# A change to a kernel

A Trainium2 kernel in raw Bass. Each change is traced through the code before it is run; then its result is given, and at the end why.

## The inputs

From the reference program:

~~~python
kernel_name = 'mk_xattn_seq_d1_seqx_r4_0bd340'
~~~

The reference program's inputs, by name, type and shape:

~~~text
x: float32 [8, 112, 256]
ctx_1024: float32 [8, 375, 256]
L0_xattn_W_qkv: float32 [768, 256]
L0_xattn_b_qkv: float32 [768]
L0_xattn_W_o: float32 [256, 256]
L0_xattn_b_o: float32 [256]
L0_xattn_ln_gamma: float32 [256]
L0_xattn_ln_beta: float32 [256]
~~~

## The kernel

This version passes the check below. Parts that the changes do not touch are left out, as marked.

~~~python
from contextlib import ExitStack
import numpy as np
import concourse.bass as bass
from concourse import mybir
F32 = mybir.dt.float32
F32R = mybir.dt.float32r
ACT = mybir.ActivationFunctionType
ALU = mybir.AluOpType
AX_X = mybir.AxisListType.X
B, Q, KV, D, H, DK = 8, 112, 375, 256, 16, 16
EPS = 1e-5
PART = 128
EC = D // PART
NC = 3
KC = KV // NC
KVP = KV + 1
NP = H // 2
NG = H // 4
UNITS = NG * NC
GB = 3
ROWS = 2
VW = DK + 1
SIDES = 2 * DK
KROW = NP * KVP
Q_STACKS = ((0, 1), (1, 3), (3, 6), (6, B))
NQ = len(Q_STACKS)
HP = NP // 2
SPREAD = PART // SIDES
PRODUCTS = ((0, 0), (0, 1), (1, 0))
AHEAD, V_AHEAD = 3, 2
VR = V_AHEAD + 1
PR = 3 * NC
MR = 3
U_OUT, U_OT, U_BIAS, U_Q, U_CONTEXT = 0, 6, 0, 11, 5
U_K = ((9, 11), (8, 10))
U_V = (2, 3, 4)
HALF = UNITS // 2
NORM_WITH = {3: 0, 4: 1, 5: 2, 6: 3, 7: 5}
U_MT = (8, 7, 6, 6, 6, 6, 5)
EARLY_HEADS = 16
EARLY_JOBS = {1: ("V", 1, 0), 3: ("V", 1, 1), 5: ("V", 1, 2), 8: ("MT", 0, 0), 11: ("K", 2, 0), 13: ("K", 2, 1)}
FIRST_JOBS = {1: (("MT", 0, 1),), 5: (("Q", 2, 0),), 6: (("Q", 2, 1),)}
# ... lines 43 to 64 left out
JOBS = (M0_JOBS, M1_JOBS, S0_JOBS, S1_JOBS)
HEADS = (2, 2, 2, 1, 2, 1, 1, 1, 2, 1, 1, 1)
FIRST_HEADS = ((2, 2, 2, 2, 2, 2, 2, 2, 1, 1, 1, 1), (2, 2, 2, 2, 2, 2, 1, 1, 1, 1, 1, 1))
MAX_HEADS = []
for _n in range(B * UNITS):
    _h = MAX_HEADS[-1].stop if MAX_HEADS else EARLY_HEADS
    _i, _u = divmod(_n, UNITS)
    MAX_HEADS.append(range(_h, min(B * H, _h + (FIRST_HEADS[_i] if _i < len(FIRST_HEADS) else HEADS)[_u])))
assert MAX_HEADS[-1].stop == B * H
def build(nc, x_nat, xT, ctxT, wT, woT, b_cols, bv_cols, b_o, gamma, beta, out):
    ctx = ExitStack()
    with ctx:
        def sb(name, shape, dt=F32):
            return ctx.enter_context(nc.sbuf_tensor(name, shape, dt))
        def sem(name):
            return ctx.enter_context(nc.semaphore(name))
        pw = sb("pw", [PART, PR * 4 * Q])
        w_raw = pw[:, 0:EC * 3 * D].rearrange("p (e n) -> p e n", e=EC)
        p_tile = pw[:, :].rearrange("p (r j q) -> p r j q", r=PR, j=4)
        w_hl = [sb(f"w_hl{s}", [PART, EC, 3 * D], F32R) for s in range(2)]
        wo = sb("wo", [PART, EC, D])
        x_space = sb("x_space", [PART, B * D])
        x_raw = x_space[:, 0:EC * B * Q].rearrange("p (e n) -> p e n", e=EC)
        xb = x_space[0:Q, :].rearrange("q (b d) -> q b d", b=B)
        k_stack = [sb(f"k_stack{i}", [PART, NP, KVP], F32R) for i in range(3)]
        c_raw = [sb(f"c_raw{i}", [PART, EC, KVP]) for i in range(2)]
        c_hl = [sb(f"c_hl{i}", [PART, 2, EC, KVP], F32R) for i in range(2)]
        k_hl = [sb(f"k_hl{i}", [PART, 2, 2, KVP], F32R) for i in range(2)]
        k_full = sb("k_full", [PART, 2, KVP])
        q_first = sb("q_first", [PART, 2, 2, 1, Q], F32R)
        q_hl = sb("q_hl", [PART, 2, 2, GB, Q], F32R)
        q_stack = [sb(f"q_stack{k}", [PART, 2, NP, b1 - b0, Q], F32R) for k, (b0, b1) in enumerate(Q_STACKS)]
        x_hl = (q_stack[3][:, :, :, :, :].rearrange("p s a b q -> p (s a b q)")[:, 0:2 * EC * B * Q]
                .rearrange("p (s e n) -> p s e n", s=2, e=EC))
        v_sb = [sb(f"v_sb{i}", [PART, NC, H, VW]) for i in range(VR)]
        ident = sb("ident", [PART, PART])
        bqk = sb("bqk", [PART, 4])
        bv = sb("bv", [PART, EC])
        bo_rows = sb("bo_rows", [Q, D])
        g_rows = sb("g_rows", [Q, D])
        be_rows = sb("be_rows", [Q, D])
        mx = [sb(f"mx{i}", [Q, 2, NP]) for i in range(2)]
        shift = [sb(f"shift{i}", [2 * NP, 2, Q], F32R) for i in range(2)]
        o_raw = [sb(f"o_raw{i}", [PART, NG * Q]) for i in range(2)]
        bv_rows = o_raw[1][:, 0:EC * Q].rearrange("p (e q) -> p e q", e=EC)
        shift_half = [sb(f"shift_half{t}", [NP, 2, Q], F32R) for t in range(2)]
        rden = sb("rden", [Q, H, 1])
        o_norm = [sb(f"o_norm{i}", [Q, H, DK]) for i in range(2)]
        o_normT = [sb(f"o_normT{i}", [PART, EC, Q]) for i in range(2)]
        z = [sb(f"z{i}", [Q, D]) for i in range(2)]
        stats = sb("stats", [Q, 6])
        mv = [sb(f"mv{i}", [Q, 2]) for i in range(2)]
        var_eps = sb("var_eps", [Q, 1])
        minus_half = sb("minus_half", [Q, 1])
        rstd = sb("rstd", [Q, 1])
        yo = [sb(f"yo{i}", [Q, D]) for i in range(2)]
        def bank(name):
            return ctx.enter_context(nc.psum_tensor(name, [PART, 512], F32))
        st_bank = [bank(f"st_bank{i}") for i in range(2)]
        mx_bank = [bank(f"mx_bank{i}") for i in range(MR)]
        pv_bank = bank("pv_bank")
        m_bank = [bank(f"m_bank{i}") for i in range(2)] + st_bank
        bqk_in, bv_in, wo_in, const_in, xb_in = sem("bqk_in"), sem("bv_in"), sem("wo_in"), sem("const_in"), [sem(f"xb_in{k}") for k in range(B // ROWS)]
        w_in = [sem(f"w_in{k}") for k in range(3)]
        x_in = [sem(f"x_in{g}") for g in range(NQ)]
        c_in = [sem(f"c_in{i}") for i in range(2)]
        q_in = [[sem(f"q_in{k}_{side}") for side in range(2)] for k in range(NQ)]
        k_in = [[sem(f"k_in{i}_{t}") for t in range(2)] for i in range(3)]
        shift_in = [sem(f"shift_in{i}") for i in range(2)]
        half_in = [sem(f"half_in{t}") for t in range(2)]
        stored = [sem(f"stored{i}") for i in range(2)]
        wk_hi, wk_lo, w_hi, w_lo, wv_lo, x_hi, x_lo = sem("wk_hi"), sem("wk_lo"), sem("w_hi"), sem("w_lo"), sem("wv_lo"), sem("x_hi"), sem("x_lo")
        c_hi, c_lo, c_pad = sem("c_hi"), sem("c_lo"), sem("c_pad")
        ident_clear, ident_ready = sem("ident_clear"), sem("ident_ready")
        pv_clear = sem("pv_clear")
        k_ones = [sem(f"k_ones{i}") for i in range(3)]
        q_clear = [sem(f"q_clear{k}") for k in range(NQ)]
        v_ones, bv_ready = sem("v_ones"), sem("bv_ready")
        m_full = [sem(f"m_full{i}") for i in range(len(JOBS))]
        q_hi, q_lo, k_hi, k_lo = sem("q_hi"), sem("q_lo"), sem("k_hi"), sem("k_lo")
        k_taken = sem("k_taken")
        v_ready = sem("v_ready")
        max_full, max_read = sem("max_full"), sem("max_read")
        shift_hi, shift_ready = sem("shift_hi"), sem("shift_ready")
        st_full, exp_done, pv_done = sem("st_full"), sem("exp_done"), sem("pv_done")
        o_raw_ready, rden_ready = sem("o_raw_ready"), sem("rden_ready")
        o_norm_ready, o_normT_ready = sem("o_norm_ready"), sem("o_normT_ready")
        bias_ready, xb_ready = sem("bias_ready"), sem("xb_ready")
        z_ready, stats_ready, mv_ready = sem("z_ready"), sem("stats_ready"), sem("mv_ready")
        half_ready, var_ready = sem("half_ready"), sem("var_ready")
        last_taken = [sem(f"last_taken{k}") for k in range(3)]
        last_norm, half_normT = sem("last_norm"), sem("half_normT")
        last_scaled, last_ready = sem("last_scaled"), sem("last_ready")
        rstd_ready, y_ready, y_scaled, yo_ready = sem("rstd_ready"), sem("y_ready"), sem("y_scaled"), sem("yo_ready")
        WIDE = UNITS * (B - 2) + 4
        LATE = WIDE + 2
        SINGLE = UNITS * (B - 2) + NC
        wide_ring = st_bank + mx_bank[0:2]
        LAST = (slice(0, 2), slice(2, 3), slice(3, 4))
        def pv_of(b, g):
            return pv_bank if b < B - 1 or g != NG // 2 else mx_bank[2]
        def take_last(copy, k):
            at = slice(LAST[k].start * Q, LAST[k].stop * Q)
            copy(o_raw[(B - 1) % 2][:, at], pv_of(B - 1, LAST[k].start)[:, at]).then_inc(last_taken[k], 1)
        def st_of(n):
            return st_bank[n % 2] if n < WIDE else wide_ring[(n - WIDE) % len(wide_ring)]
        WARM = 4
        def q_stack_of(b):
            return [b0 <= b < b1 for b0, b1 in Q_STACKS].index(True)
        def m_job(*job):
            m = [job in jobs for jobs in JOBS].index(True)
            return m, JOBS[m].index(job)
        last_read = {
            "Q": lambda k, t: (q_lo, 2 * k + t + 1),
            "K": lambda b, t: (k_lo, 2 * b + t + 1) if b < AHEAD else (k_taken, 2 * (b - AHEAD) + t + 1),
            "V": lambda b, n: (v_ready, 2 * b + n + 1),
            "BIAS": lambda: (bias_ready, 1),
            "MT": lambda b, *half: ((o_normT_ready, NORM_WITH[b] + 1) if b in NORM_WITH else
                                    (shift_ready, half[0] + 1 if b == 0 else b + 2)),
            "OT": lambda b: (o_norm_ready, b + 1),
            "ONT": lambda b: (o_normT_ready, b + 1),
            "OUT": lambda b: (z_ready, b + 1),
            "OT_LAST": lambda k: (last_norm, k + 1),
            "ONT_HALF": lambda k: (half_normT, k + 1),
        }
        def wait_full(eng, *job):
            m, n = m_job(*job)
            eng.wait_ge(m_full[m], n + 1)
            return m_bank[m]
        def q_pair(a):
            return 2 * (a % HP) + a // HP
        def q_parts(k):
            return q_first if k == 0 else q_hl
        def q_width(k):
            return (Q_STACKS[k][1] - Q_STACKS[k][0]) * Q
        def q_rows(k):
            return slice(Q_STACKS[k][0] * Q, Q_STACKS[k][1] * Q)
        def stack_q(queue, k, side):
            n = Q_STACKS[k][1] - Q_STACKS[k][0]
            queue.wait_ge(q_hi, 2 * k + 2)
            queue.wait_ge(q_lo, 2 * k + 2)
            queue.wait_ge(q_clear[k], 1)
            for slot, part in enumerate((0, 0, 1)):
                first = SPREAD * DK * side + slot
                to = q_stack[k][first:first + SPREAD * (DK - 1) + 1:SPREAD, side, :, :, :]
                at = 64 * side
                queue.dma_start(
                    to.rearrange("d a b q -> d a (b q)").bitcast(F32),
                    q_parts(k)[at:at + 64, part, :, 0:n, :].rearrange("r t b q -> r t (b q)").bitcast(F32)
                ).then_inc(q_in[k][side], 16)
        def stack_shift_half(queue, t, part):
            row = SPREAD * (part + 1) - 1
            to = q_stack[0][row:row + 1, :, :, 0, :].rearrange("p s a q -> p (s a) q")
            queue.dma_start(to[:, t:2 * NP:2, :].bitcast(F32),
                            shift_half[t][:, part, :].bitcast(F32)).then_inc(half_in[t], 16)
        block = ctx.enter_context(nc.Block())
        @block.sync
        def _(sp):
            wsrc = wT.rearrange("(e p) n -> p e n", p=PART)
            xsrc = xT.rearrange("(e p) n -> p e n", p=PART)
            csrc = ctxT.rearrange("(e p) b n -> p e b n", p=PART)
            def load_x(k):
                sp.dma_start(x_raw[:, :, q_rows(k)], xsrc[:, :, q_rows(k)]).then_inc(x_in[k], 16)
            def load_context(b):
                if b >= 2:
                    sp.wait_ge(c_lo, b - 1)
                sp.dma_start(c_raw[b % 2][:, :, 0:KV], csrc[:, :, b, :]).then_inc(c_in[b % 2], 16)
            def load_w(k):
                sp.dma_start(w_raw[:, :, k * D:(k + 1) * D], wsrc[:, :, k * D:(k + 1) * D]).then_inc(w_in[k], 16)
            load_context(0)
            load_x(0)
            load_w(0)
            load_w(2)
            load_x(1)
            load_context(1)
            load_x(2)
            load_x(3)
            load_context(2)
            def load_rows(part):
                if part == 0:
                    sp.wait_ge(x_lo, NQ)
                at = slice(ROWS * part, ROWS * (part + 1))
                sp.dma_start(xb[:, at, :], x_nat[at].rearrange("b q d -> q b d")).then_inc(xb_in[part], 16)
            def stack_k(b, t):
                sp.wait_ge(k_hi, 2 * b + t + 1)
                sp.wait_ge(k_lo, 2 * b + t + 1)
                if b >= 3:
                    sp.wait_ge(st_full, UNITS * (b - 2))
                else:
                    sp.wait_ge(k_ones[b], 1)
                for slot, part in enumerate((0, 1, 0)):
                    last = SPREAD * (SIDES - 1) + slot
# ... lines 257 to 260 left out
            def store(b):
                if b < B - 1:
                    sp.wait_ge(yo_ready, b + 1)
                else:
                    sp.wait_ge(last_ready, 1)
                sp.dma_start(out[b], yo[b % 2][:, :]).then_inc(stored[b % 2], 16)
            stack_k(0, 0)
            stack_q(sp, 0, 0)
            stack_k(0, 1)
            load_context(3)
            stack_q(sp, 1, 0)
            stack_k(1, 0)
            sp.wait_ge(shift_ready, 1)
            stack_shift_half(sp, 0, 1)
            stack_k(1, 1)
            for t in range(2):
                stack_k(2, t)
            load_context(4)
            def stack_shift(b):
                k = q_stack_of(b)
                to = q_stack[k][:, :, :, b - Q_STACKS[k][0], :].rearrange("p s a q -> p (s a) q")
                for part, ready in enumerate((shift_hi, shift_ready)):
                    sp.wait_ge(ready, b + 2)
                    row = SPREAD * (part + 1) - 1
                    sp.dma_start(to[row:row + 1, :, :].bitcast(F32),
                                 shift[b % 2][:, part, :].bitcast(F32)).then_inc(shift_in[b % 2], 16)
            for i in range(B):
                if 1 <= i < B - V_AHEAD:
                    for t in range(2):
                        stack_k(i + V_AHEAD, t)
                if i + AHEAD + 2 < B:
                    load_context(i + AHEAD + 2)
                if i + 1 < B:
                    stack_shift(i + 1)
                if i == 0:
                    stack_q(sp, 2, 0)
                if i == 3:
                    for side in range(2):
                        stack_q(sp, 3, side)
                if 1 <= i <= B // ROWS:
                    load_rows(i - 1)
                if i >= 3:
                    store(i - 3)
            for b in range(B - 3, B):
                store(b)
            for i in range(2):
                sp.wait_ge(stored[i], 16 * (B // 2))
        @block.gpsimd
        def _(pool):
            nc.gpsimd.memset(q_stack[0][:].bitcast(F32), 0.0).then_inc(q_clear[0], 1)
            nc.gpsimd.memset(k_stack[0][:].bitcast(F32), 1.0).then_inc(k_ones[0], 1)
            at = slice(2 * D, 3 * D)
            pool.wait_ge(w_hi, 2)
            pool.wait_ge(w_lo, 1)
            nc.gpsimd.tensor_tensor(w_hl[1][:, :, at], w_raw[:, :, at], w_hl[0][:, :, at].bitcast(F32),
                                    op=ALU.subtract).then_inc(wv_lo, 1)
            nc.gpsimd.memset(ident[:, :], 0.0).then_inc(ident_clear, 1)
            pool.wait_ge(ident_clear, 1)
            nc.gpsimd.affine_select(out=ident[:, :], in_=ident[:, :], compare_op=ALU.not_equal, fill=1.0,
                                    base=0, pattern=[[-1, PART]], channel_multiplier=1).then_inc(ident_ready, 1)
            nc.gpsimd.memset(minus_half[:, :], -0.5).then_inc(half_ready, 1)
            stack_q(pool, 0, 1)
            nc.gpsimd.memset(q_stack[1][:].bitcast(F32), 0.0).then_inc(q_clear[1], 1)
            stack_q(pool, 1, 1)
            def context_lo(b):
                pool.wait_ge(c_hi, b + 1)
                nc.gpsimd.tensor_tensor(c_hl[b % 2][:, 1, :, :], c_raw[b % 2][:, :, :],
                                        c_hl[b % 2][:, 0, :, :].bitcast(F32), op=ALU.subtract).then_inc(c_lo, 1)
            pool.wait_ge(c_lo, 2)
            context_lo(2)
            nc.gpsimd.memset(k_stack[2][:].bitcast(F32), 1.0).then_inc(k_ones[2], 1)
            pool.wait_ge(x_lo, 2)
            for k in range(2, NQ):
                pool.wait_ge(x_hi, k + 1)
                at = q_rows(k)
                nc.gpsimd.tensor_tensor(x_hl[:, 1, :, at], x_raw[:, :, at], x_hl[:, 0, :, at].bitcast(F32),
                                        op=ALU.subtract).then_inc(x_lo, 1)
            context_lo(3)
            nc.gpsimd.memset(q_stack[2][:].bitcast(F32), 0.0).then_inc(q_clear[2], 1)
            def clear_q():
                for t in range(2):
                    wait_full(pool, "Q", 3, t)
                for side in range(2):
                    for a in range(NP):
                        last = nc.gpsimd.memset(q_stack[3][:, side, a, :, :].bitcast(F32), 0.0)
                last.then_inc(q_clear[3], 1)
            def subtract_k(b, t):
                pool.wait_ge(k_hi, 2 * b + t + 1)
                nc.gpsimd.tensor_tensor(k_hl[b % 2][:, 1, t, :], k_full[:, t, :], k_hl[b % 2][:, 0, t, :].bitcast(F32),
                                        op=ALU.subtract).then_inc(k_lo, 1)
            def bias_into_x(part):
                pool.wait_ge(bias_ready, 1)
                pool.wait_ge(xb_in[part], 16)
                for b in range(ROWS * part, ROWS * (part + 1)):
                    nc.gpsimd.tensor_tensor(xb[:, b, :], xb[:, b, :], bo_rows[:, :], op=ALU.add).then_inc(xb_ready, 1)
            pool.wait_ge(half_ready, 1)
            def load_rest():
                pool.dma_start(bv[:], bv_cols).then_inc(bv_in, 16)
                pool.dma_start(wo[:], woT.rearrange("(e p) n -> p e n", p=PART)).then_inc(wo_in, 16)
                for tile, source in ((bo_rows, b_o), (g_rows, gamma), (be_rows, beta)):
                    pool.dma_start(tile[:], source.partition_broadcast(Q)).then_inc(const_in, 16)
            def inverse_deviation(b):
                pool.wait_ge(mv_ready, b + 1)
                if b < B - 1:
                    nc.gpsimd.tensor_scalar(var_eps[:, :], mv[b % 2][:, 1:2], EPS, None,
                                            op0=ALU.add).then_inc(var_ready, 1)
                pool.wait_ge(var_ready, b + 1)
                nc.gpsimd.tensor_tensor(rstd[:, :], var_eps[:, :], minus_half[:, :],
                                        op=ALU.pow).then_inc(rstd_ready, 1)
            def scale_rows(b):
                pool.wait_ge(rstd_ready, b + 1)
                if b >= 2:
                    pool.wait_ge(stored[b % 2], 16 * (b // 2))
                nc.gpsimd.tensor_scalar(yo[b % 2][:, :], z[b % 2][:, :], mv[b % 2][:, 0:1], rstd[:, 0:1],
                                        op0=ALU.subtract, op1=ALU.mult).then_inc(y_ready, 1)
                pool.wait_ge(y_ready, b + 1)
                nc.gpsimd.tensor_tensor(yo[b % 2][:, :], yo[b % 2][:, :], g_rows[:, :],
                                        op=ALU.mult).then_inc(y_scaled, 1)
                pool.wait_ge(y_scaled, b + 1)
                nc.gpsimd.tensor_tensor(yo[b % 2][:, :], yo[b % 2][:, :], be_rows[:, :],
                                        op=ALU.add).then_inc(yo_ready, 1)
            for i in range(B - V_AHEAD):
                if i == 3:
                    pool.wait_ge(const_in, 48)
                if i >= 3:
                    inverse_deviation(i - 3)
                    scale_rows(i - 3)
                if i == 1:
                    pool.wait_ge(st_full, UNITS + 4)
                    load_rest()
                if i + AHEAD + 1 < B:
                    context_lo(i + AHEAD + 1)
                if i == 0:
                    stack_q(pool, 2, 1)
                if i + AHEAD < B:
                    for t in range(2):
                        subtract_k(i + AHEAD, t)
                if 2 <= i < 2 + B // ROWS:
                    bias_into_x(i - 2)
                if i == 2:
                    clear_q()
            for b in range(B - V_AHEAD - 3, B - 1):
                inverse_deviation(b)
                scale_rows(b)
            inverse_deviation(B - 1)
        @block.scalar
        def _(act):
            wsrc = wT.rearrange("(e p) n -> p e n", p=PART)
            def load_w(k):
                act.dma_start(w_raw[:, :, k * D:(k + 1) * D], wsrc[:, :, k * D:(k + 1) * D]).then_inc(w_in[k], 16)
            load_w(1)
            act.dma_start(bqk[:, :], b_cols).then_inc(bqk_in, 16)
            def x_hi_part(k):
                act.wait_ge(x_in[k], 16)
                nc.scalar.copy(x_hl[:, 0, :, q_rows(k)], x_raw[:, :, q_rows(k)]).then_inc(x_hi, 1)
            def w_hi_part(k):
                act.wait_ge(w_in[k], 16)
                nc.scalar.copy(w_hl[0][:, :, k * D:(k + 1) * D], w_raw[:, :, k * D:(k + 1) * D]).then_inc(w_hi, 1)
            def context_hi(b):
                act.wait_ge(c_in[b % 2], 16 * (b // 2 + 1))
                if b < 2:
                    act.wait_ge(c_pad, b + 1)
                else:
                    wait_full(act, "V", b - 2, 1)
                nc.scalar.copy(c_hl[b % 2][:, 0, :, :], c_raw[b % 2][:, :, :]).then_inc(c_hi, 1)
            def q_hi_part(k, t):
                src = wait_full(act, "Q", k, t)
                if k >= 2:
                    for side in range(2):
                        act.wait_ge(q_in[k - 1][side], 48)
                n = Q_STACKS[k][1] - Q_STACKS[k][0]
                nc.scalar.activation(q_parts(k)[:, 0, t, 0:n, :],
                                     src[:, 0:q_width(k)].rearrange("p (b q) -> p b q", b=n),
                                     ACT.Identity,
                                     bias=bqk[:, t:t + 1]).then_inc(q_hi, 1)
            def k_hi_part(b, t):
                src = wait_full(act, "K", b, t)
                if b >= 2:
                    act.wait_ge(k_in[(b - 2) % 3][t], 48 * ((b - 2) // 3 + 1))
                nc.scalar.activation(k_hl[b % 2][:, 0, t, :], src[:, 0:KVP], ACT.Identity,
                                     bias=bqk[:, 2 + t:3 + t]).then_inc(k_hi, 1)
            def take_k(b, t):
                src = wait_full(act, "K", b, t)
                if b > AHEAD:
                    act.wait_ge(k_lo, 2 * (b - 1) + t + 1)
                nc.scalar.activation(k_full[:, t, :], src[:, 0:KVP], ACT.Identity,
                                     bias=bqk[:, 2 + t:3 + t]).then_inc(k_taken, 1)
                act.wait_ge(k_taken, 2 * (b - AHEAD) + t + 1)
                act.wait_ge(k_in[(b - 2) % 3][t], 48 * ((b - 2) // 3 + 1))
                nc.scalar.copy(k_hl[b % 2][:, 0, t, :], k_full[:, t, :]).then_inc(k_hi, 1)
            def v_part(b, n):
                src = wait_full(act, "V", b, n)
                if b >= VR:
                    act.wait_ge(pv_done, NG * (b - VR + 1))
                else:
                    act.wait_ge(v_ones, b + 1)
                c0, chunks = (0, 2) if n == 0 else (2, 1)
                nc.scalar.copy(v_sb[b % VR][0:KC, c0:c0 + chunks, :, 0:DK],
                               src[0:KC, 0:chunks * D].rearrange("p (c h d) -> p c h d", c=chunks, h=H)
                               ).then_inc(v_ready, 1)
            context_hi(0)
            x_hi_part(0)
            w_hi_part(0)
            w_hi_part(2)
# ... lines 465 to 490 left out
            def take_o(b):
                act.wait_ge(pv_done, NG * (b + 1))
                if b == 1:
                    wait_full(act, "BIAS")
                if b >= 2:
                    m, n = m_job("OT", b - 2)
                    act.wait_ge(m_full[m], n + 1)
                nc.scalar.copy(o_raw[b % 2][:, :], pv_bank[:, 0:NG * Q]).then_inc(o_raw_ready, 1)
            def take_first_half():
                act.wait_ge(pv_done, NG * (B - 1) + LAST[0].stop)
                wait_full(act, "OT", B - 3)
                take_last(nc.scalar.copy, 0)
            def take_half_t(k):
                src = wait_full(act, "ONT_HALF", k)
                nc.scalar.copy(o_normT[(B - 1) % 2][:, k, :], src[:, 0:Q]).then_inc(half_normT, 1)
            def take_o_norm_t(b, *job):
                src = wait_full(act, *job)
                if job[0] == "MT":
                    act.wait_ge(shift_ready, job[1] + 2)
                nc.scalar.copy(o_normT[b % 2][:, :, :],
                               src[:, 0:EC * Q].rearrange("p (k q) -> p k q", k=EC)).then_inc(o_normT_ready, 1)
            for i in range(B):
                for u in range(UNITS):
                    n = UNITS * i + u
                    act.wait_ge(st_full, n + 1)
                    if n >= PR:
                        act.wait_ge(pv_done, (n - PR) // NC + 1)
                    nc.scalar.activation(
                        p_tile[0:KC, n % PR, :, :],
# ... lines 520 to 535 left out
                    if u == U_CONTEXT and i + AHEAD + 1 < B:
                        context_hi(i + AHEAD + 1)
                    if i + 1 < B and u == min(U_MT[i] + 1, UNITS - 1):
                        if i + 1 in NORM_WITH:
                            take_o_norm_t(NORM_WITH[i + 1], "MT", i + 1)
# ... lines 541 to 551 left out
        def _(dve):
# ... lines 553 to 556 left out
            def x_lo_part(k):
                dve.wait_ge(x_hi, k + 1)
                at = q_rows(k)
                nc.vector.tensor_tensor(x_hl[:, 1, :, at], x_raw[:, :, at], x_hl[:, 0, :, at].bitcast(F32),
                                        op=ALU.subtract).then_inc(x_lo, 1)
            def wk_hi_part():
                dve.wait_ge(w_in[1], 16)
                nc.vector.tensor_copy(w_hl[0][:, :, D:2 * D], w_raw[:, :, D:2 * D]).then_inc(wk_hi, 1)
            def wk_lo_part(t):
                dve.wait_ge(wk_hi, 1)
                at = slice(D + t * PART, D + (t + 1) * PART)
                nc.vector.tensor_tensor(w_hl[1][:, :, at], w_raw[:, :, at], w_hl[0][:, :, at].bitcast(F32),
                                        op=ALU.subtract).then_inc(wk_lo, 1)
            def wq_lo_part():
                dve.wait_ge(w_hi, 1)
                nc.vector.tensor_tensor(w_hl[1][:, :, 0:D], w_raw[:, :, 0:D], w_hl[0][:, :, 0:D].bitcast(F32),
                                        op=ALU.subtract).then_inc(w_lo, 1)
            def context_lo(b):
                dve.wait_ge(c_hi, b + 1)
                nc.vector.tensor_tensor(c_hl[b % 2][:, 1, :, :], c_raw[b % 2][:, :, :],
                                        c_hl[b % 2][:, 0, :, :].bitcast(F32), op=ALU.subtract).then_inc(c_lo, 1)
            def q_lo_part(k, t):
                m, _ = m_job("Q", k, t)
                dve.wait_ge(q_hi, 2 * k + t + 1)
                n = Q_STACKS[k][1] - Q_STACKS[k][0]
                nc.vector.scalar_tensor_tensor(
                    out=q_parts(k)[:, 1, t, 0:n, :],
                    in0=m_bank[m][:, 0:q_width(k)].rearrange("p (b q) -> p b q", b=n),
                    scalar=bqk[:, t:t + 1], in1=q_parts(k)[:, 0, t, 0:n, :].bitcast(F32),
                    op0=ALU.add, op1=ALU.subtract).then_inc(q_lo, 1)
            def k_lo_part(b, t):
                m, _ = m_job("K", b, t)
                dve.wait_ge(k_hi, 2 * b + t + 1)
                nc.vector.scalar_tensor_tensor(
                    out=k_hl[b % 2][:, 1, t, :], in0=m_bank[m][:, 0:KVP], scalar=bqk[:, 2 + t:3 + t],
                    in1=k_hl[b % 2][:, 0, t, :].bitcast(F32), op0=ALU.add, op1=ALU.subtract).then_inc(k_lo, 1)
            def bias_rows():
                src = wait_full(dve, "BIAS")
                dve.wait_ge(const_in, 48)
                nc.vector.tensor_tensor(bo_rows[:, :], src[0:Q, 0:D], bo_rows[:, :], op=ALU.add).then_inc(bias_ready, 1)
            nc.vector.memset(k_stack[1][:].bitcast(F32), 1.0).then_inc(k_ones[1], 1)
            wk_hi_part()
# ... lines 599 to 615 left out
            def head_max(n):
                b, h = n // H, n % H
                dve.wait_ge(max_full, n + 1)
                nc.vector.tensor_reduce(mx[b % 2][:, h % 2, q_pair(h // 2):q_pair(h // 2) + 1], mx_bank[n % MR][0:Q, 0:KV],
                                        axis=AX_X, op=ALU.max, negate=True).then_inc(max_read, 1)
            def split_shift(src, to, n):
                nc.vector.tensor_copy(to[:, 0, :], src).then_inc(shift_hi, 1)
                dve.wait_ge(shift_hi, n)
                nc.vector.tensor_tensor(to[:, 1, :], src, to[:, 0, :].bitcast(F32), op=ALU.subtract).then_inc(shift_ready, 1)
            def take_shift_half(t):
                src = wait_full(dve, "MT", 0, t)
                split_shift(src[0:NP, 0:Q], shift_half[t], t + 1)
            def take_shift(b):
                src = wait_full(dve, "MT", b)
                if b >= 3:
                    dve.wait_ge(shift_in[b % 2], 32 * ((b - 1) // 2))
                split_shift(src[0:2 * NP, D:D + Q], shift[b % 2], b + 2)
            def normalise(b):
                src = wait_full(dve, "OT", b)[0:Q, :].rearrange("p (h c) -> p h c", h=H)
                nc.vector.reciprocal(rden[:, :, :], src[:, :, DK:VW]).then_inc(rden_ready, 1)
                dve.wait_ge(rden_ready, b + 1)
                nc.vector.tensor_tensor(o_norm[b % 2][:, :, :], src[:, :, 0:DK],
                                        rden[:, :, :].to_broadcast([Q, H, DK]), op=ALU.mult
                                        ).then_inc(o_norm_ready, 1)
            def layer_norm(b):
                src = wait_full(dve, "OUT", b)
                dve.wait_ge(xb_ready, b + 1)
                if b >= 2:
                    dve.wait_ge(y_ready, b - 1)
                nc.vector.tensor_tensor(z[b % 2][:, :], src[0:Q, D:2 * D], xb[:, b, :], op=ALU.add).then_inc(z_ready, 1)
                dve.wait_ge(z_ready, b + 1)
                nc.vector.bn_stats(stats[:, :], z[b % 2][:, :]).then_inc(stats_ready, 1)
                dve.wait_ge(stats_ready, b + 1)
                nc.vector.bn_aggr(mv[b % 2][:, :], stats[:, :]).then_inc(mv_ready, 1)
            def take_bv():
                dve.wait_ge(bv_in, 16)
                for e in range(EC):
                    last = nc.vector.tensor_copy(bv_rows[:, e, :], bv[:, e:e + 1].to_broadcast([PART, Q]))
                last.then_inc(bv_ready, 1)
            for n in range(EARLY_HEADS):
                head_max(n)
                if n == H // 2:
                    take_shift_half(0)
                    k_lo_part(1, 1)
                if n == 13:
                    k_lo_part(2, 0)
                if n == 15:
                    k_lo_part(2, 1)
            for i in range(B):
                for u in range(UNITS):
                    heads = MAX_HEADS[UNITS * i + u]
                    for n in heads[:1]:
                        head_max(n)
                    if u == 1 and i == 0:
                        take_shift_half(1)
                    if u in (6, 7) and i == 0:
                        q_lo_part(2, u - 6)
                    if u == U_Q and i in (1, 2):
                        q_lo_part(3, i - 1)
                    if u == 10 and i == 1:
                        take_bv()
                    if u == U_BIAS and i == 2:
                        bias_rows()
                    if u == U_OUT + 1 and i >= 3:
                        layer_norm(i - 3 if i < B - 1 else B - 3)
                    if i + 1 < B and u == U_MT[i]:
                        take_shift(i + 1)
                    if u == U_OT and 1 <= i <= 5:
                        normalise(i - 1)
                    if u == 4 and i == 6:
                        normalise(5)
                    if u == 5 and i == 6:
                        layer_norm(4)
                    if u == 4 and i == B - 1:
                        normalise(B - 2)
                    if u == 8 and i == B - 1:
                        layer_norm(B - 2)
                    if u == 8 and i == B - 2:
                        dve.wait_ge(max_read, B * H)
                        nc.vector.memset(mx_bank[2][:, :], 0.0).then_inc(pv_clear, 1)
                    for n in heads[1:]:
                        head_max(n)
            def normalise_last(k):
                g0, n = LAST[k].start, LAST[k].stop - LAST[k].start
                src = wait_full(dve, "OT_LAST", k)[0:Q, 0:n * PART].rearrange("p (h c) -> p h c", h=4 * n)
                at = slice(4 * g0, 4 * (g0 + n))
                nc.vector.reciprocal(rden[:, at, :], src[:, :, DK:VW]).then_inc(rden_ready, 1)
                dve.wait_ge(rden_ready, B + k)
                nc.vector.tensor_tensor(o_norm[(B - 1) % 2][:, at, :], src[:, :, 0:DK],
                                        rden[:, at, :].to_broadcast([Q, 4 * n, DK]), op=ALU.mult
                                        ).then_inc(last_norm, 1)
            dve.wait_ge(pv_done, NG * (B - 1) + LAST[1].stop)
            wait_full(dve, "OT", B - 3)
            take_last(nc.vector.tensor_copy, 1)
            for k in range(3):
                normalise_last(k)
            b = B - 1
            last = wait_full(dve, "OUT", b)[0:Q, D:2 * D]
            nc.vector.bn_stats(stats[:, :], last).then_inc(stats_ready, 1)
            dve.wait_ge(stats_ready, b + 1)
            dve.wait_ge(y_ready, b - 1)
            nc.vector.bn_aggr(mv[b % 2][:, :], stats[:, :]).then_inc(mv_ready, 1)
            dve.wait_ge(mv_ready, b + 1)
            dve.wait_ge(rstd_ready, b)
            nc.vector.tensor_scalar(var_eps[:, :], mv[b % 2][:, 1:2], EPS, None, op0=ALU.add).then_inc(var_ready, 1)
            dve.wait_ge(const_in, 48)
            dve.wait_ge(stored[b % 2], 16 * (b // 2))
            nc.vector.scalar_tensor_tensor(out=yo[b % 2][:, :], in0=last, scalar=mv[b % 2][:, 0:1],
                                           in1=g_rows[:, :], op0=ALU.subtract, op1=ALU.mult).then_inc(last_scaled, 1)
            dve.wait_ge(last_scaled, 1)
            dve.wait_ge(rstd_ready, B)
            nc.vector.scalar_tensor_tensor(out=yo[b % 2][:, :], in0=yo[b % 2][:, :], scalar=rstd[:, 0:1],
                                           in1=be_rows[:, :], op0=ALU.mult, op1=ALU.add).then_inc(last_ready, 1)
        @block.tensor
        def _(pe):
            def claim(*job):
                m, n = m_job(*job)
                if n >= 1:
                    kind, *at = JOBS[m][n - 1]
                    done, count = last_read[kind](*at)
                    pe.wait_ge(done, count)
                return m_bank[m], m_full[m]
            def project(dst, lhs, rhs, hi, rhs_lo, lhs_lo, products=PRODUCTS):
                for k, (a, c) in enumerate(products):
                    parts = (lhs_lo,) if a == 1 else (rhs_lo,) if c == 1 else hi
                    for semaphore, count in parts:
                        pe.wait_ge(semaphore, count)
                    for e in range(EC):
                        last = nc.tensor.matmul(dst, lhs(a, e), rhs(c, e), start=(k + e == 0),
                                                stop=(k == len(PRODUCTS) - 1 and e == EC - 1))
                return last
            def q_project(k, t):
                dst, full = claim("Q", k, t)
                project(dst[:, 0:q_width(k)], lambda a, e: w_hl[a][:, e, t * PART:(t + 1) * PART],
                        lambda a, e: x_hl[:, a, e, q_rows(k)],
                        ((x_hi, k + 1), (w_hi, 1)), (x_lo, k + 1), (w_lo, 1)).then_inc(full, 1)
            def k_project(b, t):
                dst, full = claim("K", b, t)
                project(dst[:, 0:KVP], lambda a, e: w_hl[a][:, e, D + t * PART:D + (t + 1) * PART],
                        lambda a, e: c_hl[b % 2][:, a, e, :],
                        ((c_hi, b + 1), (wk_hi, 1)), (c_lo, b + 1), (wk_lo, 2)).then_inc(full, 1)
            def k_project_first():
                dst = [claim("K", 0, t) for t in range(2)]
                parts = (((c_hi, 1), (wk_hi, 1)), ((c_lo, 1),), ())
                for k, (a, c) in enumerate(PRODUCTS):
                    for semaphore, count in parts[k]:
                        pe.wait_ge(semaphore, count)
                    for t in range(2):
                        if a == 1:
                            pe.wait_ge(wk_lo, t + 1)
                        at = slice(D + t * PART, D + (t + 1) * PART)
                        for e in range(EC):
                            last = nc.tensor.matmul(dst[t][0][:, 0:KVP], w_hl[a][:, e, at], c_hl[0][:, c, e, :],
                                                    start=(k + e == 0), stop=(a == 1 and e == EC - 1))
                        if a == 1:
                            last.then_inc(dst[t][1], 1)
            def v_project(b, c):
                if c != 1:
                    claim("V", b, c // 2)
                m, _ = m_job("V", b, c // 2)
                last = project(m_bank[m][0:KC, (c % 2) * D:(c % 2 + 1) * D],
                               lambda a, e: c_hl[b % 2][:, a, e, c * KC:(c + 1) * KC],
                               lambda a, e: w_hl[a][:, e, 2 * D:3 * D],
                               ((c_hi, b + 1), (w_hi, 2)), (wv_lo, 1), (c_lo, b + 1), products=((0, 0), (1, 0), (0, 1)))
                if c != 0:
                    last.then_inc(m_full[m], 1)
            def scores_for_max(n):
                b, h = n // H, n % H
                if h % (H // 2) == 0:
                    pe.wait_ge(k_in[b % 3][h // (H // 2)], 48 * (b // 3 + 1))
                k = q_stack_of(b)
                if h < 2 and b == Q_STACKS[k][0]:
                    pe.wait_ge(q_in[k][h], 48)
                if n >= MR:
                    pe.wait_ge(max_read, n - MR + 1)
                side = h % 2
                nc.tensor.matmul(mx_bank[n % MR][0:Q, 0:KVP],
                                 q_stack[k][:, side, q_pair(h // 2), b - Q_STACKS[k][0], :],
                                 k_stack[b % 3][:, h // 2, :], start=True, stop=True).then_inc(max_full, 1)
            def transpose_max_half(t):
                dst, full = claim("MT", 0, t)
                pe.wait_ge(max_read, H // 2 * (t + 1))
                nc.tensor.transpose(dst[0:NP, 0:Q], mx[0][:, :, :].rearrange("q s a -> q (s a)")[:, t:2 * NP:2],
                                    ident[0:Q, 0:Q]).then_inc(full, 1)
            def transpose_max(b):
                dst, full = claim("MT", b)
                pe.wait_ge(max_read, H * (b + 1))
                if b in NORM_WITH:
                    norm_columns(dst, NORM_WITH[b])
                nc.tensor.transpose(dst[0:2 * NP, D:D + Q], mx[b % 2][:, :, :].rearrange("q s a -> q (s a)"),
                                    ident[0:Q, 0:Q]).then_inc(full, 1)
            def shifted_scores(i, u):
                n, g, c = UNITS * i + u, u // NC, u % NC
                qk = q_stack_of(i)
                if i == 0 and u % HALF == 0:
                    pe.wait_ge(half_in[u // HALF], 32)
                if i >= 1 and u == 0:
                    pe.wait_ge(shift_in[i % 2], 32 * ((i + 1) // 2))
                if n < WIDE + 2:
                    if n >= 2:
# ... lines 816 to 824 left out
                last.then_inc(st_full, 1)
            def values(b, g, chunks=range(NC)):
                pe.wait_ge(exp_done, UNITS * b + NC * g + chunks[-1] + 1)
                if g == 0 and chunks[0] == 0:
                    pe.wait_ge(v_ready, 2 * b + 2)
# ... lines 830 to 835 left out
                for c in chunks:
                    for j in range(4):
                        last = nc.tensor.matmul(pv_of(b, g)[32 * j:32 * j + VW, g * Q:(g + 1) * Q],
                                                v_sb[b % VR][0:KC, c, 4 * g + j, :],
                                                p_tile[0:KC, (UNITS * b + NC * g + c) % PR, j, :],
                                                start=(c == 0), stop=(c == NC - 1))
                if chunks[-1] == NC - 1:
                    last.then_inc(pv_done, 1)
            def transpose_o(b):
                dst, full = claim("OT", b)
                pe.wait_ge(o_raw_ready, b + 1)
                for g in range(NG):
                    last = nc.tensor.transpose(dst[0:Q, g * PART:(g + 1) * PART],
                                               o_raw[b % 2][:, g * Q:(g + 1) * Q], ident[:, :])
                last.then_inc(full, 1)
            def norm_columns(dst, b):
                pe.wait_ge(o_norm_ready, b + 1)
                flat = o_norm[b % 2][:, :, :].rearrange("q h d -> q (h d)")
                for k in range(EC):
                    last = nc.tensor.transpose(dst[:, k * Q:(k + 1) * Q], flat[:, k * PART:(k + 1) * PART],
                                               ident[0:Q, 0:Q])
                return last
            def transpose_o_norm(b):
                dst, full = claim("ONT", b)
                norm_columns(dst, b).then_inc(full, 1)
            def out_project(b):
                dst, full = claim("OUT", b)
                pe.wait_ge(o_normT_ready, b + 1)
                for k in range(EC):
                    last = nc.tensor.matmul(dst[0:Q, D:2 * D], o_normT[b % 2][:, k, :], wo[:, k, :],
                                            start=(k == 0), stop=(k == EC - 1))
                last.then_inc(full, 1)
            def transpose_last(k):
                dst, full = claim("OT_LAST", k)
                pe.wait_ge(last_taken[k], 1)
                if k == 1:
                    pe.wait_ge(exp_done, UNITS * B - 2)
                for g in range(LAST[k].start, LAST[k].stop):
                    at = (g - LAST[k].start) * PART
                    last = nc.tensor.transpose(dst[0:Q, at:at + PART], o_raw[(B - 1) % 2][:, g * Q:(g + 1) * Q],
                                               ident[:, :])
                last.then_inc(full, 1)
            def residual():
                dst, _ = claim("OUT", B - 1)
                pe.wait_ge(xb_ready, B)
                nc.tensor.matmul(dst[0:Q, D:2 * D], ident[0:Q, 0:Q], xb[:, B - 1, :], start=True, stop=False)
            def transpose_norm_half(k):
                dst, full = claim("ONT_HALF", k)
                pe.wait_ge(last_norm, (1, 3)[k])
                pe.wait_ge(exp_done, UNITS * B - 3)
                flat = o_norm[(B - 1) % 2][:, :, :].rearrange("q h d -> q (h d)")
                nc.tensor.transpose(dst[:, 0:Q], flat[:, k * PART:(k + 1) * PART], ident[0:Q, 0:Q]).then_inc(full, 1)
            def out_half(k):
                pe.wait_ge(half_normT, k + 1)
                m, _ = m_job("OUT", B - 1)
                last = nc.tensor.matmul(m_bank[m][0:Q, D:2 * D], o_normT[(B - 1) % 2][:, k, :], wo[:, k, :],
                                        start=False, stop=(k == 1))
                if k == 1:
                    last.then_inc(m_full[m], 1)
            def bias_of_values():
                pe.wait_ge(bv_ready, 1)
                pe.wait_ge(wo_in, 16)
                dst, full = claim("BIAS")
                for e in range(EC):
                    last = nc.tensor.matmul(dst[0:Q, 0:D], bv_rows[:, e, :], wo[:, e, :], start=(e == 0),
                                            stop=(e == EC - 1))
                last.then_inc(full, 1)
# ... lines 903 to 908 left out
            for t in range(2):
                q_project(0, t)
            for c in range(NC):
                v_project(0, c)
            for t in range(2):
# ... lines 914 to 926 left out
            for i in range(B):
                for u in range(UNITS):
                    n = UNITS * i + u
                    heads = MAX_HEADS[n]
                    shifted_scores(i, u)
                    if u == UNITS - 1 and i == B - 1:
                        out_project(B - 2)
                    for h in heads[:1]:
                        scores_for_max(h)
                    if i == B - 1 and u in (5, 8, 11):
                        values(i, u // NC - 1)
                    elif n >= SINGLE and u % NC == 1 + (n > LATE) and not (i == B - 1 and u > 2):
                        values(*divmod(n // NC - 1, NG))
                    elif n < SINGLE and u % HALF == 1 and n > 2:
                        for group in (n // NC - 2, n // NC - 1):
                            values(*divmod(group, NG))
                    if i == 0:
# ... lines 944 to 961 left out
                    if u == 6 and i == B - 1:
                        transpose_o_norm(B - 2)
                    if u == UNITS - 1 and i == B - 1:
                        transpose_last(0)
                    if i + V_AHEAD < B and u in U_V:
# ... lines 967 to 981 left out
def by_stack(a):
    rest = a.shape[1:]
    return a.reshape(2, 4, 2, DK, *rest).transpose(0, 2, 3, 1, *range(4, 4 + len(rest))).reshape(D, *rest)
def kernel(x, ctx_1024, L0_xattn_W_qkv, L0_xattn_b_qkv, L0_xattn_W_o, L0_xattn_b_o, L0_xattn_ln_gamma,
# ... lines 986 to 1005 left out
    args = [nc.dram_tensor(name, a.shape, mybir.dt.from_np(a.dtype), kind="ExternalInput").ap()
            for name, a in arrays.items()]
    out = nc.dram_tensor("out", (B, Q, D), F32, kind="ExternalOutput").ap()
# ... lines 1009 to 1011 left out
~~~

## The check

Each version is built for the chip and then run in the instruction-level simulator with its race detector on. The run must end, and the outputs must be finite and agree with the reference within bounds. A version can fail by a data race, a semaphore race, a deadlock, NaN or inf, wrong values, a read of memory that it has not written, or a refusal by the build. The simulator fills memory that was never written with NaN and refuses most reads of bytes that still belong to an earlier tile. The race detector takes semaphore waits and drains, with what follows from them, as order. Queue order serves between TensorE's matmuls and transposes, except in the row-tile case below; on another engine it does not order a compute instruction's write after an earlier compute instruction's read, whatever the distance. It also counts as data races, when nothing orders them, two engines on one PSUM bank and 32-partition quadrant, reads included; two matmuls from different row tiles of one tiling mode into one bank and quadrant; and two Pool instructions in which different Q7 cores both read or both write the same 16 partitions, the cores being counted from each operand's start partition. A wait on an engine's compute instruction covers its earlier compute instructions. Most reads of SBUF or PSUM bytes last written under another tensor's name are refused, padding included.

## Change 1, to the kernel above

~~~diff
--- before.py
+++ after.py
@@ -158,7 +158,7 @@
         rstd_ready, y_ready, y_scaled, yo_ready = sem("rstd_ready"), sem("y_ready"), sem("y_scaled"), sem("yo_ready")
         WIDE = UNITS * (B - 2) + 4
         LATE = WIDE + 2
-        SINGLE = UNITS * (B - 2) + NC
+        SINGLE = UNITS * (B - 1) + NC
         wide_ring = st_bank + mx_bank[0:2]
         LAST = (slice(0, 2), slice(2, 3), slice(3, 4))
         def pv_of(b, g):
@@ -361,12 +361,8 @@
                     pool.dma_start(tile[:], source.partition_broadcast(Q)).then_inc(const_in, 16)
             def inverse_deviation(b):
                 pool.wait_ge(mv_ready, b + 1)
-                if b < B - 1:
-                    nc.gpsimd.tensor_scalar(var_eps[:, :], mv[b % 2][:, 1:2], EPS, None,
-                                            op0=ALU.add).then_inc(var_ready, 1)
-                pool.wait_ge(var_ready, b + 1)
-                nc.gpsimd.tensor_tensor(rstd[:, :], var_eps[:, :], minus_half[:, :],
-                                        op=ALU.pow).then_inc(rstd_ready, 1)
+                nc.gpsimd.scalar_tensor_tensor(out=rstd[:, :], in0=mv[b % 2][:, 1:2], scalar=EPS, in1=minus_half[:, :],
+                                               op0=ALU.add, op1=ALU.pow).then_inc(rstd_ready, 1)
             def scale_rows(b):
                 pool.wait_ge(rstd_ready, b + 1)
                 if b >= 2:
@@ -716,8 +712,6 @@
             dve.wait_ge(y_ready, b - 1)
             nc.vector.bn_aggr(mv[b % 2][:, :], stats[:, :]).then_inc(mv_ready, 1)
             dve.wait_ge(mv_ready, b + 1)
-            dve.wait_ge(rstd_ready, b)
-            nc.vector.tensor_scalar(var_eps[:, :], mv[b % 2][:, 1:2], EPS, None, op0=ALU.add).then_inc(var_ready, 1)
             dve.wait_ge(const_in, 48)
             dve.wait_ge(stored[b % 2], 16 * (b // 2))
             nc.vector.scalar_tensor_tensor(out=yo[b % 2][:, :], in0=last, scalar=mv[b % 2][:, 0:1],
~~~

### Trace

1. The diff, hunk by hunk.
   - Hunk 1: `SINGLE` changes from `UNITS * (B - 2) + NC` = 75 to `UNITS * (B - 1) + NC` = 87. It affects when PE calls `values`, and through that `pv_done`, `p_tile` slots and `pv_bank`.
   - Hunk 2: `inverse_deviation` replaces a `tensor_scalar` into `var_eps`, a `var_ready` wait and a `tensor_tensor` pow with one Pool `scalar_tensor_tensor`. It reads `mv` and `minus_half` and writes `rstd`.
   - Hunk 3: the DVE tail loses the `rstd_ready` wait at 7 and the write of `var_eps` with its `var_ready` increment.

2. Is each group of values still issued exactly once? NG = 4, UNITS = 12, HALF = 6.
   - First trips: n = 7 gives groups 0, 1 and n = 13 gives 2, 3, as before. n = 73 gives 22, 23.
   - Old tail: 24 at n = 76, 25 at 80, 26 at 83, 27 at 86.
   - New tail: n = 79 gives 24, 25 and n = 85 gives 26, 27. From n = 87 the middle branch is shut by `not (i == B - 1 and u > 2)`.
   - u = 5, 8, 11 of the last batch give (7,0), (7,1), (7,2) as before. No group is lost or doubled.

3. Can the delay of group 24 close a cycle with the exponentials? ACT waits `pv_done` at `(n - PR) // NC + 1`, PR = 9.
   - Units 78 to 80 need 24, which n = 73 supplied. Unit 81 needs 25.
   - At n = 79, group 25 waits `exp_done` 78, which means unit 77, and that unit needs `pv_done` 23. It holds.
   - Unit 81 also needs `st_full` 82, which PE issues after n = 79, so nothing PE issues before that call could depend on it.

4. The same test at n = 85: group 27 waits `exp_done` 84, which means unit 83, needing `pv_done` 25. It stands at 26. Unit 84 needs 26 and unit 87 needs 27, while n = 85 brings 28. Values (7,0) waits for `exp_done` 87, where unit 86 needs 26. Values (7,2) waits for 93, where unit 92 needs 28. No cycle appears. The ring waits inside `shifted_scores` are left out.

5. Does `take_o(6)` lose its supply? It waits `pv_done` 28, now issued at n = 85 rather than 86, so earlier. The reuse guard of `pv_bank` inside `values` lies in omitted lines, which the diff leaves alone. `v_part(7, n)` waits 20, already reached by batch 5.

6. Who writes the bytes the new Pool operation reads? `mv[b % 2]` comes from `bn_aggr`, closed by `pool.wait_ge(mv_ready, b + 1)`. `minus_half` is filled by Pool, closed by `pool.wait_ge(half_ready, 1)`. Shapes are all [112, 1] from partition 0, so each Q7 core stays on its own partitions. The arithmetic `(var + EPS) ** -0.5` is the same.

7. Can `rstd` be overwritten during a read? `scale_rows(b - 1)` reads it and Pool then waits `y_ready` at b before the next `inverse_deviation`. DVE reads it at the end after `rstd_ready` 8. Both are ordered.

8. Can DVE overwrite `mv` under the fused read? The aggregate for b = 7 waits `y_ready` 6, covering the `tensor_scalar` of `scale_rows(5)` and Pool's compute before it. `mv[1]` is safe. Earlier batches use `y_ready` at b - 1 likewise.

9. What did the removed `rstd_ready` wait at 7 protect? Only `var_eps`, which has no writer or reader left. `yo[1]` is protected by `stored[1]` at 48, the three stores 1, 3, 5. No `var_ready` wait remains either.

10. Is the new instruction legal on its engine? Every printed `scalar_tensor_tensor` is on VectorE: `q_lo_part`, `k_lo_part` and the tail. Pool is given only `tensor_tensor`, `tensor_scalar`, `memset`, `affine_select` and DMAs. The DVE tail folds the scaling into two such operations, while `scale_rows` on Pool spends three operations on the same formula. That pattern fits an instruction Pool does not take, but it is indirect evidence. The Trainium skill, on the GPSIMD engine, shows `TENSOR_TENSOR` there and does not say whether the scalar-tensor-tensor form is accepted. The operands themselves are SBUF fp32, so no PSUM rule is involved.

11. Weighing: the schedule, buffers and semaphores close on the printed lines, with `rstd` closed by `y_ready`. The remaining exposure is a form of instruction new to Pool. If the hardware rules exclude it, the build stops before anything runs, on every schedule. The forecast is a build refusal, held with moderate confidence, and a pass is the alternative.

Verdict before the run: the build refuses it (chance of passing: 36 in 100).

### Result

The version was refused by the build.

~~~text
ValueError: I-344: Engine Pool is invalid for TensorScalarPtr instruction. Must be DVE. A scalar_tensor_tensor runs only on the Vector engine (DVE), and the compiler refuses the program. Use nc.vector.scalar_tensor_tensor
  line 1003, in kernel: build(nc, *args, out)
  line 308, in build: @block.gpsimd
  line 382, in _: inverse_deviation(i - 3)
  line 364, in inverse_deviation: nc.gpsimd.scalar_tensor_tensor(out=rstd[:, :], in0=mv[b % 2][:, 1:2], scalar=EPS, in1=minus_half[:, :],
~~~

## Trying a fix

Step 10 found it: I-344 refuses `nc.gpsimd.scalar_tensor_tensor` at line 364, reached from `inverse_deviation(i - 3)` at line 382, because Pool cannot take this form. The exponent is constant, so a two-operation `tensor_scalar`, the form in `scale_rows`, keeps the fusion on Pool.

~~~diff
--- before.py
+++ after.py
@@ -362,6 +362,6 @@
             def inverse_deviation(b):
                 pool.wait_ge(mv_ready, b + 1)
-                nc.gpsimd.scalar_tensor_tensor(out=rstd[:, :], in0=mv[b % 2][:, 1:2], scalar=EPS, in1=minus_half[:, :],
-                                               op0=ALU.add, op1=ALU.pow).then_inc(rstd_ready, 1)
+                nc.gpsimd.tensor_scalar(rstd[:, :], mv[b % 2][:, 1:2], EPS, -0.5,
+                                        op0=ALU.add, op1=ALU.pow).then_inc(rstd_ready, 1)
             def scale_rows(b):
                 pool.wait_ge(rstd_ready, b + 1)
~~~

`scale_rows` already gives Pool a `tensor_scalar` with two operations, and the earlier kernel ran `ALU.pow` on Pool. The new line computes the same power, and `mv_ready` and `y_ready` order its reads and its write of `rstd`. The counts do not change. The risks are that `pow` with an immediate is refused on Pool, and that the build refusal hid a fault in the later values schedule, whose guards are partly left out. A pass is more likely. Chance of passing: 73 in 100.

The patched version was refused by the build.

~~~text
AssertionError: tensor_scalar on nc.gpsimd: op0=add and op1=pow must each be one of bypass, add, subtract, mult, max, min, is_equal, is_gt, is_ge, is_le, is_lt, the Pool engine's TENSOR_SCALAR op set (neuron-cc: NCC_IXCG966 "Instruction engine check failed (Pool)"; a bit-vector op pair is a Vector-engine-only form there, NCC_IBIR766). not_equal and the bit-vector ops run on nc.vector.tensor_scalar; divide, pow, mod and abs_max on neither engine's tensor_scalar
  line 1003, in kernel: build(nc, *args, out)
  line 308, in build: @block.gpsimd
  line 382, in _: inverse_deviation(i - 3)
  line 364, in inverse_deviation: nc.gpsimd.tensor_scalar(rstd[:, :], mv[b % 2][:, 1:2], EPS, -0.5,
~~~

### A second try, on top of the first

The run shows that the first patch fell short. Its diagnosis of I-344 was right, but the replacement is refused too. The message names `op0=add` and `op1=pow` at line 364: the `tensor_scalar` op set of Pool contains `add` and lacks `pow`, and the Vector engine's `tensor_scalar` has no `pow` either. The power passed earlier only as a Pool `tensor_tensor` with `minus_half`. A repair with that form has to supply the sum to it as a tensor, so `var_eps` is written first and the power waits for `var_ready`. The `if b < B - 1` condition stays out: hunk 3 removed the tail's write of `var_eps`, so Pool must write it for all eight batches, or the last wait for 8 would never end. Only the fusion is undone. The removal of the DVE handoff and the new `SINGLE` remain.

~~~diff
--- before.py
+++ after.py
@@ -362,6 +362,9 @@
             def inverse_deviation(b):
                 pool.wait_ge(mv_ready, b + 1)
-                nc.gpsimd.tensor_scalar(rstd[:, :], mv[b % 2][:, 1:2], EPS, -0.5,
-                                        op0=ALU.add, op1=ALU.pow).then_inc(rstd_ready, 1)
+                nc.gpsimd.tensor_scalar(var_eps[:, :], mv[b % 2][:, 1:2], EPS, None,
+                                        op0=ALU.add).then_inc(var_ready, 1)
+                pool.wait_ge(var_ready, b + 1)
+                nc.gpsimd.tensor_tensor(rstd[:, :], var_eps[:, :], minus_half[:, :],
+                                        op=ALU.pow).then_inc(rstd_ready, 1)
             def scale_rows(b):
                 pool.wait_ge(rstd_ready, b + 1)
~~~

Both instructions are those that the passing kernel gave Pool. `var_ready` now rises once per batch on Pool and reaches 8. Each write of `var_eps` follows the `y_ready` wait of the batch before, which covers the earlier power. The remaining risk is `SINGLE` = 87: the traced counts close, but guards of `pv_bank` and of the score ring lie in left-out lines. A pass is likely. Chance of passing: 86 in 100.

The patched version passed the check.

The pass confirms that Pool accepts the `tensor_scalar` add followed by the `tensor_tensor` power, now for all eight batches; the patched version was not run on a chip. The patch cures the fault for the check. It gives up the fusion, so `var_eps` and a `var_ready` wait per batch return, while the last batch still needs no write of `var_eps` on DVE. `SINGLE` = 87 passed with the rest.

## Why change 1 failed

The deciding rule comes from the message of the first run: a `scalar_tensor_tensor` is accepted only on the Vector engine, and its operands, shapes and waits play no part in the refusal. Before the change, `inverse_deviation` kept to forms that Pool takes, an add through `tensor_scalar` and a power through `tensor_tensor`. `SINGLE` has no share in the refusal.

On a chip. The build refuses this version, so no program exists and nothing reaches a chip.

The trace in hindsight. The forecast of a build refusal was right. Step 10 decided it, by inference from which engine each printed use runs on. Step 2 holds: the issue points 73, 79 and 85 recount correctly, and from n = 87 the single-group branch is shut by `not (i == B - 1 and u > 2)`, the last branch by `n < SINGLE`. The waits of steps 3 and 4 recount as well. Step 4 left the waits in `shifted_scores` open; the patched version keeps `SINGLE` = 87 and passes, which settles that doubt for the check.

To carry over. When a change gives an engine an instruction form that it did not have before, check first that the form is accepted there: a `scalar_tensor_tensor` is DVE only, however clean its operands and waits are. Check the operations of a replacement form as well: Pool's `tensor_scalar` takes `add` and not `pow`.
